# A change to a kernel

A Trainium2 kernel in raw Bass. Each change is traced through the code before it is run; then its result is given, and at the end why.

## The inputs

The reference program's inputs, by name, type and shape:

~~~text
x: float32 [128, 64, 128]
ctx_1024: float32 [128, 64, 128]
mask_BxS2_if0: int32 [128, 64]
mask_1x1xSxS2_if1: int32 [1, 1, 64, 64]
L0_attn_Wq: float32 [128, 128]
L0_attn_bq: float32 [128]
L0_attn_Wk: float32 [128, 128]
L0_attn_bk: float32 [128]
L0_attn_Wv: float32 [128, 128]
L0_attn_bv: float32 [128]
L0_attn_dist_emb: float32 [255, 8]
L0_attn_Wo: float32 [128, 128]
L0_attn_bo: float32 [128]
L0_attn_ln_gamma: float32 [128]
L0_attn_ln_beta: float32 [128]
L0_xattn_Wk: float32 [128, 128]
L0_xattn_bk: float32 [128]
L0_xattn_Wv: float32 [128, 128]
L0_xattn_bv: float32 [128]
L0_xattn_Wq: float32 [128, 128]
L0_xattn_bq: float32 [128]
L0_xattn_Woff: float32 [80, 128]
L0_xattn_boff: float32 [80]
L0_xattn_Wo: float32 [128, 128]
L0_xattn_bo: float32 [128]
L0_ffn_w1: float32 [8, 128, 64]
L0_ffn_b1: float32 [8, 64]
L0_ffn_w2: float32 [8, 64, 128]
L0_ffn_b2: float32 [8, 128]
L0_ffn_centroids: float32 [8, 128]
L0_ffn_w_route: float32 [8, 128]
L1_attn_Wq: float32 [256, 128]
L1_attn_Wkv_down: float32 [64, 128]
L1_attn_Wk_up: float32 [256, 64]
L1_attn_Wv_up: float32 [256, 64]
L1_attn_Wo: float32 [128, 256]
L1_xattn_Wq: float32 [128, 128]
L1_xattn_bq: float32 [128]
L1_xattn_Wk: float32 [128, 128]
L1_xattn_bk: float32 [128]
L1_xattn_Wv: float32 [128, 128]
L1_xattn_bv: float32 [128]
L1_xattn_Wo: float32 [128, 128]
L1_xattn_bo: float32 [128]
L1_ffn_gate_W: float32 [128, 8]
L1_ffn_gate_b: float32 [8]
L1_ffn_expert_W: float32 [8, 128, 128]
L1_ffn_expert_b: float32 [8, 128]
~~~

## The kernel

This version passes the check below. Parts that the changes do not touch are left out, as marked.

~~~python
from contextlib import ExitStack
import concourse.bass as bass
from concourse import mybir
F32 = mybir.dt.float32
F16 = mybir.dt.float16
BF16 = mybir.dt.bfloat16
I32 = mybir.dt.int32
ALU = mybir.AluOpType
ACT = mybir.ActivationFunctionType
AX = mybir.AxisListType.X
B, S, D = 128, 64, 128
P = 128
TILES = B * S // P
G = 2
PHASE = {"a0": 0, "g0": 1, "f0": 2, "a1": 2, "a2": 3, "f1": 3}
# ... lines 16 to 18 left out
H16, D8 = 16, 8
H8, D32 = 8, 32
NK = 5
HP = H16 // 2
NS = HP * NK * 2
# ... lines 24 to 26 left out
R8 = float(D8) ** -0.5
R32 = float(D32) ** -0.5
NEG = -1e9 * float(D8) ** 0.5
EPS_LN = 1e-5
QT = 4
M_SLOTS = 4
UNITS = 512
# ... lines 34 to 46 stand in the diff
    "f0_gates": 1, "f0_gatesT": 1, "f0_gated": 1,
    "f1_xT": 1, "f1_shifted": 1, "f1_exp": 1, "f1_p": 1, "f1_rank": 1,
})
for _n in ("a0i", "a0", "g0", "f0", "a1", "a2", "f1"):
    SIGNALS.update({f"{_n}_var": 1, f"{_n}_rstd": 1})
SIGNALS["out_x"] = 1
def psum_plan():
    plan = {"M": {}, "S": {}}
    for stage, g in ORDER:
        for kind, name in STAGE_USES.get(stage, ()):
            d = plan[kind]
            n = M_SLOTS if kind == "M" else 2
            before = list(d)[len(d) - n] if len(d) >= n else None
            d[(name, g)] = (len(d) % n, len(d) // n, before)
    return plan
def slots(stage):
    p = PHASE[stage[:2]]
    return range(p * G, (p + 1) * G)
# ... lines 65 to 71 stand in the diff
     ("f1_A", 2), ("f1_B", 4), ("f1_B2", 4), ("f1_C", 9), ("f1_D", 3), ("f1_E", 2)],
]
def interleave(chains):
    at = []
    for p, chain in enumerate(chains):
        total, done = sum(w for _, w in chain), 0
        for stage, w in chain:
            at.append((done / total, p, stage))
            done += w
    return [stage for _, _, stage in sorted(at)]
ORDER = [(stage, g) for stage in interleave(CHAINS) for g in slots(stage)]
STAGE_USES = {}
for _l in ("a0", "a1", "a2"):
# ... lines 85 to 94 left out
STAGE_USES["a1_L"] = [("M", "a1_lat")]
STAGE_USES.update({
    "g0_A": [("M", "g0_xT")],
    "g0_B": [("M", "g0_q"), ("M", "g0_kv")],
    "g0_C": [("M", "g0_off")],
    "g0_D": [("M", "g0_idxT")],
    "g0_E0": [("M", f"g0_eq{n}") for n in range(5)],
# ... lines 102 to 108 stand in the diff
    "f0_C": [("M", "f0_gT")],
    "f0_D": [("M", "f0_gb")],
    "f0_E": [("M", "f0_o")],
    "f1_A": [("M", "f1_xT")],
    "f1_B": [("M", "f1_gs")],
    "f1_C": [("S", "f1_y"), ("M", "f1_gT")],
    "f1_D": [("M", "f1_b")],
})
READ_BY = {"a0_scores": "a0_summed", "a1_scores": "a1_shifted", "a2_scores": "a2_shifted", "a1_lat": "a1_latent",
           "g0_xT": "g0_cT", "g0_q": "g0_qtok", "g0_kv": "g0_kv", "g0_off": "g0_pos", "g0_idxT": "g0_idxT",
           "f0_xT": "f0_xT", "f0_lg": "f0_logits", "f0_h": "f0_h", "f0_gT": "f0_gatesT", "f0_gb": "f0_gated",
           "f1_xT": "f1_xT", "f1_gs": "f1_scored", "f1_y": "f1_mixed", "f1_gT": "f1_gatesT", "f1_b": "f1_biased", "a0_xT": "a0_xT", "a1_xT": "a1_xT", "a2_xT": "a2_cT"}
for _l in ("a0", "a1", "a2"):
    READ_BY.update({f"{_l}_qk": f"{_l}_qk", f"{_l}_v": f"{_l}_v", f"{_l}_pT0": f"{_l}_probsT0", f"{_l}_pT1": f"{_l}_probsT1",
# ... lines 123 to 132 stand in the diff
    u = ap.unsqueeze(axis)
    shape = list(u.shape)
    shape[axis] = n
    return u.broadcast_to(shape)
def decoder_kernel(nc, A, out):
    tok = lambda a: a.rearrange("b s d -> (b s) d").rearrange("(t p) d -> t p d", p=P)
    x_t, ctx_t, out_t = tok(A["x"]), tok(A["ctx"]), tok(out)
    rel = nc.dram_tensor("rel_scores", [B, S, H16, S], F32, kind="Internal").ap()
    rel_t = rel.rearrange("b l h r -> (b l) (h r)").rearrange("(t p) n -> t p n", p=P)
    with ExitStack() as ctx:
        def sb(name, shape, dt=F32, c=ctx):
            return c.enter_context(nc.sbuf_tensor(name, shape, dt))
        def sem(name):
            return ctx.enter_context(nc.semaphore(name))
        psS = ctx.enter_context(nc.psum_tensor("psS", [P, 2, 2 * UNITS], F32))
        psM = ctx.enter_context(nc.psum_tensor("psM", [P, M_SLOTS, UNITS], F32))
        loaded_weights = sem("loaded_weights")
        prepared = sem("prepared")
        x4_loaded = sem("x4_loaded")
        rel_stored = sem("rel_stored")
        x_loaded = sem("x_loaded")
        c_loaded = {p: sem(f"c_loaded{p}") for p in (1, 3)}
        out_stored = sem("out_stored")
        sig = {n: sem(n) for n in SIGNALS}
# ... lines 157 to 162 stand in the diff
        W = {}
        for name, a in A.items():
            if name in ("x", "ctx") or name.startswith("rel_") or name.startswith("bc_"):
                continue
            W[name] = sb("w_" + name, list(a.shape), a.dtype)
        for name, a in A.items():
# ... lines 169 to 177 left out
        bqm = {l: sb(f"{l}_bqm", [P, 4]) for l in ("a0", "a2")}
# ... lines 179 to 181 left out
        with ExitStack() as c0:
# ... lines 183 to 189 left out
            with nc.Block() as block:
                @block.sync
                def _(sp):
                    sp.sem_inc(rel_stored, 1)
                    sp.sem_inc(out_stored, 1)
                    for name, w in W.items():
# ... lines 196 to 202 left out
                        else:
                            sp.dma_start(w[:], a).then_inc(loaded_weights, 16)
                    sp.dma_start(emb[:, 0, :], A["rel_fwd"]).then_inc(loaded_weights, 16)
                    sp.dma_start(emb[:, 1, :], A["rel_rev"]).then_inc(loaded_weights, 16)
                    sp.dma_start(m2[S:P, :], A["mask_ss"]).then_inc(loaded_weights, 16)
                @block.vector
                def _(dve):
                    steps = [0]
                    def link(ins):
                        steps[0] += 1
                        ins.then_inc(dve_step, 1)
                        dve.wait_ge(dve_step, steps[0])
# ... lines 215 to 225 left out
                    for p in range(2):
                        dve.tensor_scalar(lsel[:, p, :], W["seq_of_tile"][:, p * TILES:(p + 1) * TILES], lrow[:, 1:2],
                                          None, ALU.mult).then_inc(prepared, 1)
# ... lines 229 to 236 left out
                    dve.tensor_scalar(cn[:, :], W["centroids"][:, :], css[:, 2:3], None, ALU.mult).then_inc(prepared, 1)
# ... lines 238 to 256 left out
        with ExitStack() as c1:
            q_all = sb("q_all", [P, B * S], c=c1)
            k_all = sb("k_all", [P, B * S], c=c1)
            with ExitStack() as c2:
                x4 = sb("x_quad", [P, QT, D], c=c2)
                xT4 = sb("xT_quad", [P, QT * P], c=c2)
                with nc.Fori(0, TILES // QT) as it:
                    with nc.Block() as block:
                        @block.sync
                        def _(sp):
                            sp.dma_start(x4[:, :, :], x_t[bass.ds(it * QT, QT)].rearrange("g p d -> p g d")).then_inc(
                                x4_loaded, 16)
                        @block.tensor
                        def _(pe):
                            pe.wait_ge(x4_loaded, it * 16 + 16)
# ... lines 272 to 274 left out
                            pe.wait_ge(sig["a0_xT"], 1)
# ... lines 276 to 278 left out
                        def _(act):
                            act.wait_ge(m_full[0], 1)
                            act.copy(xT4[:, :], psM[:, 0, :]).then_inc(sig["a0_xT"], 1)
# ... lines 282 to 290 left out
            with ExitStack() as c2:
# ... lines 292 to 295 left out
                CH = 4
# ... lines 297 to 299 left out
                with nc.Fori(0, HP // 2) as it:
                    with nc.Block() as block:
# ... lines 302 to 324 left out
                        def _(act):
                            act.wait_ge(rel_stored, it * (16 * NCH) + 1)
                            for j in range(2):
                                for c in range(NCH):
                                    n = j * NCH + c
                                    act.wait_ge(k_full, n + 1)
                                    src = banks[n % 4].rearrange("p (r h l) -> p r h l", h=2, l=S)
# ... lines 332 to 335 left out
                        def _(dve):
                            for j in range(2):
                                for way in range(2):
                                    for h in range(2):
                                        dve.tensor_scalar(epair[:, j, way, h, :], emb[:, way, :],
                                                          W["head16"][:, bass.ds(it * 4 + (2 * j + h), 1)], None,
                                                          ALU.mult).then_inc(pair_ready, 1)
                            for j in range(2):
                                dve.wait_ge(k_free, (j + 1) * NCH)
                                for c in range(NCH):
                                    n = j * NCH + c
                                    dve.wait_ge(q_full, n + 1)
                                    part = rbuf[j][:, c * CH:(c + 1) * CH, :, :].rearrange("p l h r -> p (l h r)")
                                    dve.tensor_tensor(part, banks[4 + n % 4], part, ALU.add).then_inc(q_free, 1)
                        @block.sync
                        def _(sp):
                            for j in range(2):
                                for c in range(NCH // 2):
                                    sp.wait_ge(q_free, j * NCH + 2 * c + 2)
# ... lines 355 to 363 left out
        x_in = gs("x_in", [P, D], (0,))
        c_in = gs("c_in", [P, D], (1, 3))
# ... lines 366 to 379 left out
        small = gs("small", [P, 3, NS], (1, 2, 3))
# ... lines 381 to 390 left out
        kbd = [None if g // G == 1 else work[g][:, 0:1024].rearrange("p (t b h r) -> p t b h r", t=2, b=2, h=4) if g // G == 2
# ... lines 392 to 398 left out
        q_tok = hbuf
        dist = gs("dist", [P, 2, NS], (1,))
        hat = gs("hat", [P, HP * NK, 2, 2], (1,))
# ... lines 402 to 404 left out
        onehot = view(low, (1,), lambda w: w[:, :].bitcast(BF16).rearrange("p (n q) -> p n q", q=P))
        kv = view(low, (1,), lambda w: w[:, 0:UNITS])
        kvc = view(low, (1,), lambda w: w[:, UNITS:1280].bitcast(BF16).rearrange("p (c n) -> p c n", c=3))
        bigp = view(low, (1,), lambda w: w[:, :])
        table = gs("table", [P, 3, 2, UNITS], (1,), BF16)
        wts = view(mix, (1,), lambda w: w[:, 2 * P:2 * P + 2 * NS])
        lc = gs("lc", [P, 3], (1,))
        samp = gs("samp", [P, 2 * HP * NK, 32], (1,))
        def after(eng, name, g, k=None):
            per = SIGNALS[name]
            k = per if k is None else k
            g = g % G
            first = IN_FIRST_HALF.get(name, per)
            eng.wait_ge(sig[name], g * first + k if k <= first else G * first + g * (per - first) + k - first)
# ... lines 419 to 425 left out
        def fullM(eng, name, g):
            s, n, _ = plan["M"][(name, g)]
            eng.wait_ge(m_full[s], n + 1)
            return psM[:, s, :]
# ... lines 430 to 448 left out
        def tile(turn, g):
            return bass.ds(((turn + (PAIRS - g // G)) % PAIRS) * G + g % G, 1)
        all_rel = 16 * (S // 8) * HP + 1
        with nc.Block() as block:
# ... lines 453 to 470 left out
            def _(pool):
                pool.wait_ge(rel_stored, all_rel)
                for g in slots("g0"):
                    pool.memset(table[g][:], 0.0).then_inc(pool_step, 1)
            @block.sync
            def _(sp):
                sp.wait_ge(rel_stored, all_rel)
                for g in slots("a0"):
                    sp.dma_start(x_in[g][:, :], x_t[g]).then_inc(x_loaded, 16)
                for l in ("g0", "a2"):
                    p = PHASE[l]
                    for g in slots(l):
                        sp.dma_start(c_in[g][:, :], ctx_t[(PAIRS - p) * G + g % G]).then_inc(c_loaded[p], 16)
        nc.all_engine_barrier(sems_to_clear=turn_sems)
        with nc.Fori(0, TURNS) as it:
            with nc.Block() as block:
                @block.sync
# ... lines 488 to 505 stand in the diff
                        if l in x_ready:
                            after(pe, x_ready[l], g)
                        elif g % G == 0 and l == "a0":
                            pe.wait_ge(x_loaded, (it + 1) * (16 * G))
                        elif g % G == 0 and l in ("g0", "a2"):
                            pe.wait_ge(c_loaded[PHASE[l]], (it + 1) * (16 * G))
                        ps, full = takeM(pe, f"{l}_xT", g)
# ... lines 513 to 516 left out
                    def qk(l, g):
# ... lines 518 to 528 left out
                        else:
                            kin = xT[g][:, :] if l == "a0" else cT[g][:, 0:P]
                            pe.matmul(ps[:, 0:P], W[f"{l}_wq"][:, :], xT[g][:, :], start=True, stop=True)
                            mm = pe.matmul(ps[:, P:2 * P], W[f"{l}_wk"][:, :], kin, start=True, stop=True)
# ... lines 533 to 538 stand in the diff
                            for p in range(2):
                                mm = pe.matmul(ps[S * p:S * p + S, b * vk:(b + 1) * vk], vin[:, b * S:(b + 1) * S],
                                               vw[:, p * vk:(p + 1) * vk], start=True, stop=True)
                        mm.then_inc(full, 1)
                    def scores(l, g):
                        after(pe, f"{l}_masked", g)
# ... lines 545 to 592 left out
                    def sample_inputs(g):
# ... lines 594 to 616 left out
                    def spread_idx(g, hf):
                        after(pe, "g0_idxT", g)
                        for u in range(5 * hf, 5 * hf + 5):
                            ps, full = takeM(pe, f"g0_eq{u}", g)
                            for i in range(4):
                                half, n = divmod(4 * u + i, 20)
                                mm = pe.matmul(ps[:, i * P:(i + 1) * P], W["spread"][:, n * P:(n + 1) * P],
# ... lines 624 to 633 stand in the diff
                                for k in range(NK):
                                    for part in range(3):
                                        rhs = table[g][:, part, :, (b * HP + n) * 32:(b * HP + n + 1) * 32].rearrange(
                                            "p h (w d) -> p w h d", d=D8)
                                        mm = pe.matmul(ps[b * S:(b + 1) * S, k * 64:(k + 1) * 64],
                                                       onehot[g][:, (n - 4 * hf) * NK + k, b * S:(b + 1) * S], rhs,
                                                       start=(part == 0), stop=(part == 2))
# ... lines 641 to 650 left out
                    def transpose_gates(g):
                        after(pe, "f0_gates", g)
                        ps, full = takeM(pe, "f0_gT", g)
                        pe.transpose(ps[0:E, 0:P], small[g][:, 0, 0:E], ident[:, :]).then_inc(full, 1)
# ... lines 655 to 678 left out
                    def transpose_gates1(g):
                        after(pe, "f1_gates", g)
                        ps, full = takeM(pe, "f1_gT", g)
                        pe.transpose(ps[0:E, 0:P], small[g][:, 0, 0:E], ident[:, :]).then_inc(full, 1)
# ... lines 683 to 686 left out
                    run = {"g0_B": sample_inputs, "g0_C": offsets, "g0_D": transpose_idx,
                           "g0_E0": lambda g: spread_idx(g, 0), "g0_F0": lambda g: sample(g, 0),
                           "g0_E1": lambda g: spread_idx(g, 1), "g0_F1": lambda g: sample(g, 1),
                           "f0_B": router, "f0_C": transpose_gates, "f0_D": spread_gates, "f0_E": experts_out,
                           "a1_L": latent, "f1_B": scores1,
                           "f1_C": lambda g: (expert_outputs(g), transpose_gates1(g)), "f1_D": expert_bias}
                    for stage, g in ORDER:
                        l, s = stage.split("_")
                        if stage in run:
# ... lines 696 to 702 stand in the diff
                        elif stage in STAGE_USES:
                            {"B": qk, "V": values, "C": scores, "D": transpose_probs, "E": probs_values, "F": transpose_ctx,
                             "G": project}[s](l, g)
                @block.scalar
                def _(act):
                    def copy_xT(l, g):
                        ps = fullM(act, f"{l}_xT", g)
                        ins = act.copy(xT[g][:, :], ps[:, 0:P])
                        ins.then_inc(sig[f"{l}_xT"], 1)
                        if l in ("g0", "a2"):
                            act.copy(cT[g][:, 0:P], ps[:, P:2 * P]).then_inc(sig[f"{l}_cT"], 1)
                    def copy_qk(l, g):
# ... lines 715 to 718 left out
                        else:
                            for c in range(4):
                                act.activation(qm[g][:, c, :], ps[:, 0:P], ACT.Identity, bias=bqm[l][:, c:c + 1],
                                               scale=W["group4"][:, c:c + 1]).then_inc(sig[f"{l}_qk"], 1)
                            act.activation(qk_sb[g][:, 1, :], ps[:, P:2 * P], ACT.Identity,
                                           bias=W[f"{l}_bk"][:, 0:1]).then_inc(sig[f"{l}_qk"], 1)
                    def exponential(l, g):
                        n = heads_of[l][0] * S
                        after(act, f"{l}_shifted", g)
                        act.activation(probs[g][:, 0:n], probs[g][:, 0:n], ACT.Exp,
                                       scale=R32 if l == "a1" else R8).then_inc(sig[f"{l}_probs"], 1)
# ... lines 730 to 735 left out
                    def copy_ctxT(l, g):
                        ps = fullM(act, f"{l}_cT", g)
                        n = 2 if l == "a1" else 1
                        act.copy(attT[g][:, 0:n, :].rearrange("p c q -> p (c q)"), ps[:, 0:n * P]).then_inc(sig[f"{l}_ctxT"], 1)
                    def latent(g):
                        ps = fullM(act, "a1_lat", g)
                        act.copy(latT[g][:, :], ps[0:LAT, 0:P]).then_inc(sig["a1_latent"], 1)
                    def high_parts(g):
                        after(act, "g0_kv", g)
                        act.copy(kvc[g][:, 0, :], kv[g][:, :]).then_inc(sig["g0_hi"], 1)
                    def middle_parts(g):
                        after(act, "g0_rest", g)
                        act.copy(kvc[g][:, 1, :], kv[g][:, :]).then_inc(sig["g0_mid"], 1)
                    def hats(g):
                        after(act, "g0_dist", g)
                        act.activation(dist[g][:, :, :], dist[g][:, :, :], ACT.Abs).then_inc(sig["g0_hat"], 1)
                    def idxT_copy(g):
# ... lines 753 to 764 stand in the diff
                            act.copy(samp[g][:, n * 10:(n + 1) * 10, :].rearrange("p n w -> p (n w)"), ps[:, 0:NK * 64]).then_inc(
                                sig["g0_sampled"], 1)
                    def sample_exp(g):
                        after(act, "g0_shifted", g)
                        act.activation(small[g][:, 1, :], small[g][:, 1, :], ACT.Exp, scale=0.5 * R8).then_inc(sig["g0_probs"], 1)
                    def logits(g):
                        ps = fullM(act, "f0_lg", g)
                        act.copy(small[g][:, 2, 0:2 * E], ps[:, 0:2 * E]).then_inc(sig["f0_logits"], 1)
# ... lines 773 to 776 left out
                    def gate_exp(g):
                        after(act, "f0_shifted", g)
                        act.activation(small[g][:, 1, 0:E], small[g][:, 1, 0:E], ACT.Exp).then_inc(sig["f0_exp"], 1)
# ... lines 780 to 782 left out
                    def gatesT1(g):
                        ps = fullM(act, "f1_gT", g)
                        act.copy(latT[g][0:E, :], ps[0:E, 0:P]).then_inc(sig["f1_gatesT"], 1)
                    def gate1_exp(g):
                        after(act, "f1_shifted", g)
                        act.activation(small[g][:, 1, 0:E], small[g][:, 1, 0:E], ACT.Exp).then_inc(sig["f1_exp"], 1)
# ... lines 789 to 795 stand in the diff
                        run[f"{l}_A"] = [lambda g, l=l: copy_xT(l, g)]
                    for l in ("a0", "a1", "a2"):
                        for s, f in (("B", copy_qk), ("C", exponential), ("D", copy_probsT), ("F", copy_ctxT)):
                            run[f"{l}_{s}"] = [lambda g, l=l, f=f: f(l, g)]
                    for stage, g in ORDER:
                        for f in run.get(stage, ()):
                            f(g)
                @block.vector
                def _(dve):
                    steps = [0]
                    def link(ins):
                        steps[0] += 1
                        ins.then_inc(dve_step, 1)
                        dve.wait_ge(dve_step, steps[0])
                    def bc(name, n=D):
                        return W["bc_" + name][:, 0:n]
                    def values(l, g):
# ... lines 813 to 816 left out
                        for p in range(2):
                            r = slice(S * p, S * p + S)
                            src = ps[r, 0:2 * n * d].rearrange("p (b n d) -> p b n d", b=2, n=n)
# ... lines 820 to 824 left out
                            ins.then_inc(sig[f"{l}_v"], 1)
                    def shift(l, g):
# ... lines 827 to 831 left out
                        src = ps[:, 0:n]
                        if l == "a0":
                            dve.wait_ge(rel_loaded[g], 16)
                            dve.tensor_tensor(pr, src, pr, ALU.add).then_inc(sig["a0_summed"], 1)
                            after(dve, "a0_summed", g)
                            src = pr
                        if l == "a2":
                            dve.copy_predicated(src.rearrange("p (h r) -> p h r", r=S), spread(masked[:, :], 1, heads),
                                                spread(negs[:, 0:1].broadcast_to([P, heads]), 2, S)).then_inc(sig["a2_where"], 1)
                            after(dve, "a2_where", g)
                        link(dve.tensor_reduce(rmax[g][:, 0:heads], src.rearrange("p (h r) -> p h r", r=S), AX, ALU.max))
                        dve.tensor_tensor(pr3, src.rearrange("p (h r) -> p h r", r=S),
                                          spread(rmax[g][:, 0:heads], 2, S),
                                          ALU.subtract).then_inc(sig[f"{l}_shifted"], 1)
                    def masks(l, g):
                        after(dve, f"{l}_qk", g)
# ... lines 848 to 856 stand in the diff
                        o = ps[:, 0:heads * (d + 1)].rearrange("p (h d) -> p h d", h=heads)
                        link(dve.reciprocal(rmax[g][:, 0:heads].unsqueeze(2), o[:, :, d:d + 1]))
                        dve.tensor_tensor(att[g][:, 0:heads * d].rearrange("p (h d) -> p h d", h=heads), o[:, :, 0:d],
                                          spread(rmax[g][:, 0:heads], 2, d), ALU.mult).then_inc(sig[f"{l}_ctx"], 1)
# ... lines 861 to 866 left out
                    def residual(l, g):
                        ps = fullM(dve, f"{l}_o", g)
                        add = x_of[l][g][:, :] if l in ("a1", "f0") else xb[g][:, :]
                        if l in ("a0", "g0", "a2"):
                            after(dve, f"{l}_xb", g)
                        dve.tensor_tensor(hbuf[g][:, :], ps[:, 0:D], add, ALU.add).then_inc(sig[f"{l}_added"], 1)
                        after(dve, f"{l}_added", g)
                        moments("a0i" if l == "a0" else l, g)
# ... lines 875 to 887 left out
                    def sample_inputs(g):
                        ps = fullM(dve, "g0_q", g)
                        dve.tensor_scalar(qk_sb[g][:, 0, :], ps[:, 0:P], W["g0_bq"][:, 0:1], None, ALU.add).then_inc(sig["g0_qT"], 1)
                        dve.tensor_tensor(q_tok[g][:, :], ps[:, P:2 * P], bc("g0_bq"), ALU.add).then_inc(sig["g0_qtok"], 1)
                        ps = fullM(dve, "g0_kv", g)
                        dve.tensor_tensor(kv[g][:, :].rearrange("p (n w) -> p n w", n=2 * HP), ps.rearrange("p (n w) -> p n w", n=2 * HP),
                                          bc("g0_bkv", UNITS).rearrange("p (n w) -> p n w", n=2 * HP), ALU.add).then_inc(sig["g0_kv"], 1)
# ... lines 895 to 919 stand in the diff
                            link(dve.tensor_scalar(hat[g][:, :, e, :], dist[g][:, e, :].rearrange("p (n h) -> p n h", h=2),
                                                   -1.0, 1.0, ALU.mult, ALU.add))
                        hh = hat[g][:, :, :, :].rearrange("p n e h -> p (n e h)")
# ... lines 923 to 935 stand in the diff
                        link(dve.tensor_tensor(sc[:, :], sc[:, :], hh, ALU.mult))
                        sv = sc[:, :].rearrange("p (n e h) -> p n e h", e=2, h=2)
                        s1 = small[g][:, 1, :]
                        s1n = s1.rearrange("p (n h) -> p n h", h=2)
                        link(dve.tensor_tensor(s1n, sv[:, :, 0, :], sv[:, :, 1, :], ALU.add))
                        by_head = s1.rearrange("p (n k h) -> p n h k", n=HP, h=2)
                        mx = rmax[g][:, :].rearrange("p (n h) -> p n h", h=2)
                        link(dve.tensor_reduce(mx, by_head, AX, ALU.max))
                        k3 = s1.rearrange("p (n k h) -> p n k h", n=HP, h=2)
# ... lines 945 to 951 stand in the diff
                        k3 = s1.rearrange("p (n k h) -> p n k h", n=HP, h=2)
                        mx = rmax[g][:, :].rearrange("p (n h) -> p n h", h=2)
                        mxb = spread(mx, 2, NK)
                        after(dve, "g0_probs", g)
                        link(dve.tensor_reduce(mx, by_head, AX, ALU.add))
# ... lines 957 to 967 stand in the diff
                        link(dve.tensor_tensor(hbuf[g][:, :], x_f[g][:, :], x_f[g][:, :], ALU.mult))
                        dve.tensor_reduce(rstd[g][:, 0:1], hbuf[g][:, :], AX, ALU.add).then_inc(sig["f0_sq"], 1)
                    def route(g):
                        lg = small[g][:, 2, :]
# ... lines 972 to 978 left out
                        dve.tensor_scalar(small[g][:, 1, 0:E], lg[:, 16:24], lg[:, 24:25], None, ALU.subtract).then_inc(sig["f0_shifted"], 1)
                    def route_gates(g):
# ... lines 981 to 985 left out
                        dve.tensor_scalar(small[g][:, 0, 0:E], lg[:, 40:48], lg[:, 49:50], None, ALU.mult).then_inc(sig["f0_gates"], 1)
                    def gate_hidden(g):
                        ps = fullM(dve, "f0_gb", g)
                        after(dve, "f0_h", g)
                        dve.tensor_tensor(hT[g][:, :], hT[g][:, :], ps, ALU.mult).then_inc(sig["f0_gated"], 1)
                    def mixture(g):
                        ps = fullM(dve, "f1_gs", g)
                        lg = small[g][:, 2, :]
                        dve.tensor_tensor(lg[:, 0:E], ps[:, 0:E], bc("f1_gb", E), ALU.add).then_inc(sig["f1_scored"], 1)
# ... lines 995 to 997 left out
                        dve.tensor_scalar(small[g][:, 1, 0:E], lg[:, 0:E], lg[:, 8:9], None, ALU.subtract).then_inc(sig["f1_shifted"], 1)
                    def mixture_gates(g):
# ... lines 1000 to 1003 left out
                        dve.tensor_scalar(lg[:, 16:24], small[g][:, 1, 0:E], lg[:, 10:11], None, ALU.mult).then_inc(sig["f1_p"], 1)
                    def mixture_weights(g):
# ... lines 1006 to 1013 left out
                        dve.tensor_scalar(small[g][:, 0, 0:E], lg[:, 32:40], lg[:, 12:13], 0.5, ALU.mult,
                                          ALU.mult).then_inc(sig["f1_gates"], 1)
                    def mixture_out(g):
                        after(dve, "f1_gates", g)
                        ps = fullS(dve, "f1_y", g)
                        dve.tensor_tensor(probs[g][:, :].rearrange("p (e f) -> p e f", e=E), ps.rearrange("p (e f) -> p e f", e=E),
                                          spread(small[g][:, 0, 0:E], 2, D), ALU.mult).then_inc(sig["f1_mixed"], 1)
# ... lines 1021 to 1023 left out
                    def finish(g):
                        ps = fullM(dve, "f1_b", g)
                        dve.tensor_tensor(hbuf[g][:, :], ps[:, 0:D], hbuf[g][:, :], ALU.add).then_inc(sig["f1_biased"], 1)
                        after(dve, "f1_biased", g)
                        moments("f1", g)
                    def output(g):
# ... lines 1030 to 1038 stand in the diff
                           "a0_H": [inner_norm], "a0_I": [lambda g: hand_over("a0", g)],
                           "a1_H": [lambda g: hand_over("a1", g)], "a2_H": [lambda g: hand_over("a2", g)],
                           "f1_B": [mixture], "f1_B2": [mixture_gates], "f1_C": [mixture_weights, mixture_out],
                           "f1_D": [finish], "f1_E": [output]}
                    for l in ("a0", "a1", "a2"):
                        for s, f in (("C", shift), ("E", normalise), ("G", residual)):
                            run[f"{l}_{s}"] = [lambda g, l=l, f=f: f(l, g)]
# ... lines 1046 to 1051 left out
                def _(pool):
                    steps = [0]
                    def link(ins):
                        steps[0] += 1
                        ins.then_inc(pool_step, 1)
                        pool.wait_ge(pool_step, steps[0])
                    def bias_residual(l, g):
                        after(pool, f"{l}_xT", g)
                        pool.tensor_tensor(xb[g][:, :], x_of[l][g][:, :], W[f"bc_{l}_bo"][:, :], ALU.add).then_inc(sig[f"{l}_xb"], 1)
# ... lines 1061 to 1064 left out
                    def sampling_index(g):
# ... lines 1066 to 1084 left out
                        link(pool.tensor_tensor(w[1], w[1], w[0], ALU.subtract))
                        link(pool.tensor_scalar(w[1], w[1], 0.0, float(S - 2), ALU.max, ALU.min))
                        i0 = idx[g][:, :, 0:40]
                        pool.tensor_scalar(i0, w[1].rearrange("p (a n) -> p a n", a=2), -32.0, None,
                                           ALU.add).then_inc(sig["g0_idx"], 1)
                        after(pool, "g0_idx", g, 1)
# ... lines 1091 to 1096 stand in the diff
                        other = spread(p, 1, E)
                        own = spread(p, 2, E)
                        r3 = ranks[g][:, :].rearrange("p (a b) -> p a b", a=E)
                        d3 = pw[g][:, 1, 0:64].rearrange("p (a b) -> p a b", a=E)
                        e3 = pw[g][:, 0, 0:64].rearrange("p (a b) -> p a b", a=E)
                        link(pool.tensor_tensor(d3, other, own, ALU.subtract))
                        link(pool.tensor_scalar(r3, d3, 0.0, None, ALU.is_gt))
                        link(pool.tensor_scalar(e3, d3, 0.0, None, ALU.is_equal))
                        link(pool.tensor_tensor(e3, e3, W["bc_lower"][:, :].rearrange("p (a b) -> p a b", a=E), ALU.mult))
                        pool.tensor_tensor(r3, r3, e3, ALU.add).then_inc(sig["f1_rank"], 1)
                    def norm_of_x(g):
# ... lines 1108 to 1114 stand in the diff
                           "f1_D": lambda g: rsqrt("f1", g, EPS_LN)}
                    for stage, g in ORDER:
                        if stage in run:
                            run[stage](g)
            nc.all_engine_barrier(sems_to_clear=turn_sems)
        nc.sync.wait_ge(out_stored, 16 * G * TURNS + 1)
        for loaded in (x_loaded, c_loaded[1], c_loaded[3]):
            nc.sync.wait_ge(loaded, 16 * G * (TURNS + 1))
def _layout(i):
# ... lines 1124 to 1145 left out
    wv = split_heads(i["L0_xattn_Wv"].T, H16, D8).reshape(D, 2, HP, 1, D8)
# ... lines 1147 to 1218 left out
~~~

## The check

Each version is built for the chip and then run in the instruction-level simulator with its race detector on. The run must end, and the outputs must be finite and agree with the reference within bounds. A version can fail by a data race, a semaphore race, a deadlock, NaN or inf, wrong values, a read of memory that it has not written, or a refusal by the build. The simulator fills memory that was never written with NaN and refuses most reads of bytes that still belong to an earlier tile.

## Change 1, to the kernel above

~~~diff
--- before.py
+++ after.py
@@ -34,13 +34,13 @@
 SIGNALS = {}
 for _l in ("a0", "a1", "a2"):
     SIGNALS.update({
-        f"{_l}_xT": 1, f"{_l}_qk": 2 if _l == "a1" else 5, f"{_l}_masked": 8 if _l == "a1" else 4, f"{_l}_v": 2, f"{_l}_shifted": 1, f"{_l}_probs": 1,
+        f"{_l}_xT": 1, f"{_l}_qk": 2 if _l == "a1" else 5, f"{_l}_masked": 2 if _l == "a1" else 1, f"{_l}_v": 2, f"{_l}_shifted": 1, f"{_l}_probs": 1,
         f"{_l}_probsT0": 1, f"{_l}_probsT1": 1, f"{_l}_ctx": 1, f"{_l}_ctxT": 1, f"{_l}_xb": 1, f"{_l}_added": 1,
     })
 SIGNALS.update({
     "g0_cT": 1, "a2_cT": 1, "a1_latent": 1, "a0_x": 1, "a1_x": 1, "a2_x": 1, "g0_x": 1, "f0_x": 1, "f1_x": 1,
     "g0_xT": 1, "g0_qT": 1, "g0_qtok": 1, "g0_pos": 1, "g0_kv": 1, "g0_hi": 1, "g0_rest": 1, "g0_mid": 1,
-    "g0_table": 6, "g0_dist": 1, "g0_idx": 2, "g0_idxT": 1, "g0_hat": 1, "g0_onehotA": 7, "g0_onehotV": 3, "g0_added": 1, "f0_added": 1, "a0_summed": 1, "a2_where": 1, "f1_scored": 1, "f1_mixed": 1,
+    "g0_lo": 1, "g0_products": 1, "g0_weights": 1, "g0_weighted": 1, "g0_dist": 1, "g0_idx": 2, "g0_idxT": 1, "g0_hat": 1, "g0_onehot": 10, "g0_added": 1, "f0_added": 1, "a0_summed": 1, "a2_where": 1, "f1_scored": 1, "f1_mixed": 1,
     "f1_gates": 1, "f1_gatesT": 1, "f1_biased": 1, "g0_sampled": 8,
     "g0_shifted": 1, "g0_probs": 1, "g0_ctx": 1, "g0_ctxT": 1, "g0_xb": 1,
     "f0_xT": 1, "f0_sq": 1, "f0_rnorm": 1, "f0_logits": 1, "f0_h": 4, "f0_shifted": 1, "f0_exp": 1,
@@ -65,7 +65,7 @@
 CHAINS = [
     [("a0_A", 2), ("a0_B", 3), ("a0_V", 2), ("a0_C", 9), ("a0_D", 6), ("a0_E", 4), ("a0_F", 2), ("a0_G", 3), ("a0_H", 3), ("a0_I", 3)],
     [("g0_A", 2), ("g0_B", 5), ("g0_C", 2), ("g0_B2", 3), ("g0_B3", 7), ("g0_D", 3), ("g0_E0", 5), ("g0_F0", 6), ("g0_E1", 5),
-     ("g0_F1", 6), ("g0_G", 10), ("g0_G2", 10), ("g0_H", 3), ("g0_I", 2)],
+     ("g0_F1", 6), ("g0_G", 10), ("g0_G2", 6), ("g0_G3", 4), ("g0_H", 3), ("g0_I", 2)],
     [("f0_A", 3), ("f0_B", 7), ("f0_C", 4), ("f0_D", 3), ("f0_E", 4), ("f0_F", 2),
      ("a1_A", 2), ("a1_L", 2), ("a1_B", 3), ("a1_V", 2), ("a1_C", 6), ("a1_D", 4), ("a1_E", 4), ("a1_F", 2), ("a1_G", 3), ("a1_H", 2)],
     [("a2_A", 2), ("a2_B", 3), ("a2_V", 2), ("a2_C", 9), ("a2_D", 6), ("a2_E", 4), ("a2_F", 2), ("a2_G", 3), ("a2_H", 2),
@@ -102,7 +102,7 @@
     "g0_F0": [("M", f"g0_s{n}") for n in range(HP // 2)],
     "g0_E1": [("M", f"g0_eq{n}") for n in range(5, 10)],
     "g0_F1": [("M", f"g0_s{n}") for n in range(HP // 2, HP)],
-    "g0_G2": [("M", "g0_cT")],
+    "g0_G3": [("M", "g0_cT")],
     "g0_H": [("M", "g0_o")],
     "f0_A": [("M", "f0_xT")],
     "f0_B": [("M", "f0_lg"), ("M", "f0_h")],
@@ -123,10 +123,9 @@
                     f"{_l}_pv": f"{_l}_ctx"})
 for _l in ("a0", "g0", "f0", "a1", "a2"):
     READ_BY.update({f"{_l}_cT": f"{_l}_ctxT", f"{_l}_o": f"{_l}_added"})
-ONEHOT_BY = "AVAVAAVAAA"
-IN_FIRST_HALF = {"g0_sampled": 4, "g0_onehotA": ONEHOT_BY[:5].count("A"), "g0_onehotV": ONEHOT_BY[:5].count("V")}
+IN_FIRST_HALF = {"g0_sampled": 4, "g0_onehot": 5}
 for _n in range(10):
-    READ_BY[f"g0_eq{_n}"] = (f"g0_onehot{ONEHOT_BY[_n]}", ONEHOT_BY[:_n + 1].count(ONEHOT_BY[_n]))
+    READ_BY[f"g0_eq{_n}"] = ("g0_onehot", _n + 1)
 for _n in range(HP):
     READ_BY[f"g0_s{_n}"] = ("g0_sampled", _n + 1)
 def spread(ap, axis, n):
@@ -157,6 +156,7 @@
         m_full = [sem(f"m_full{i}") for i in range(M_SLOTS)]
         s_full = [sem(f"s_full{i}") for i in range(2)]
         dve_step = sem("dve_step")
+        table_filled = {g: sem(f"table_filled{g}") for g in slots("g0")}
         rel_loaded = [sem(f"rel_loaded{g}") for g in range(G)]
         pool_step = sem("pool_step")
         turn_sems = range(sig[next(iter(SIGNALS))].num, pool_step.num + 1)
@@ -488,18 +488,29 @@
                 def _(sp):
                     for g in slots("a0"):
                         sp.dma_start(probs[g][:, :], rel_t[tile(it, g)].rearrange("o p d -> (o p) d")).then_inc(rel_loaded[g], 16)
-                    for l in ("g0", "a2"):
-                        for g in slots(l):
-                            after(sp, f"{l}_cT", g)
-                            sp.dma_start(c_in[g][:, :], ctx_t[tile(it + 1, g)].rearrange("o p d -> (o p) d")).then_inc(
-                                c_loaded[PHASE[l]], 16)
-                    for g in slots("f1"):
+                    def next_context(l, g):
+                        after(sp, f"{l}_cT", g)
+                        sp.dma_start(c_in[g][:, :], ctx_t[tile(it + 1, g)].rearrange("o p d -> (o p) d")).then_inc(
+                            c_loaded[PHASE[l]], 16)
+                    def next_input(g):
+                        after(sp, "a0_x", g)
+                        sp.dma_start(x_in[g][:, :], x_t[tile(it + 1, g)].rearrange("o p d -> (o p) d")).then_inc(x_loaded, 16)
+                    def fill_table(g):
+                        after(sp, "g0_hi", g)
+                        after(sp, "g0_mid", g)
+                        after(sp, "g0_lo", g)
+                        for p in range(2):
+                            r = slice(S * p, S * p + S)
+                            sp.dma_start(table[g][r, :, p, :], kvc[g][r, :, :]).then_inc(table_filled[g], 16)
+                    def store(g):
                         after(sp, "out_x", g)
                         sp.dma_start(out_t[tile(it, g)].rearrange("o p d -> (o p) d"), x_out[g][:, :]).then_inc(
                             out_stored, 16)
-                    for g in slots("a0"):
-                        after(sp, "a0_x", g)
-                        sp.dma_start(x_in[g][:, :], x_t[tile(it + 1, g)].rearrange("o p d -> (o p) d")).then_inc(x_loaded, 16)
+                    run = {"g0_C": lambda g: next_context("g0", g), "a2_C": lambda g: next_context("a2", g),
+                           "g0_B3": fill_table, "f1_E": store, "a0_I": next_input}
+                    for stage, g in ORDER:
+                        if stage in run:
+                            run[stage](g)
                 @block.tensor
                 def _(pe):
                     def transpose_x(l, g):
@@ -533,6 +544,7 @@
                         mm.then_inc(full, 1)
                     def values(l, g):
                         vin, vw, vk = {"a0": (xT, W["a0_wv"], S), "a1": (latT, W["a1_wv"], 2 * S), "a2": (cT, W["a2_wv"], S)}[l]
+                        after(pe, {"a0": "a0_xT", "a1": "a1_latent", "a2": "a2_cT"}[l], g)
                         vin = vin[g]
                         ps, full = takeM(pe, f"{l}_v", g)
                         for b in range(2):
@@ -624,10 +636,8 @@
                                                idxT[g][:, half, :], start=True, stop=True)
                             mm.then_inc(full, 1)
                     def sample(g, hf):
-                        after(pe, "g0_table", g)
-                        upto = 5 * hf + 5
-                        after(pe, "g0_onehotA", g, ONEHOT_BY[:upto].count("A"))
-                        after(pe, "g0_onehotV", g, ONEHOT_BY[:upto].count("V"))
+                        pe.wait_ge(table_filled[g], 32)
+                        after(pe, "g0_onehot", g, 5 * hf + 5)
                         for n in range(4 * hf, 4 * hf + 4):
                             ps, full = takeM(pe, f"g0_s{n}", g)
                             for b in range(2):
@@ -696,7 +706,7 @@
                             run[stage](g)
                         elif s == "A":
                             transpose_x(l, g)
-                        elif stage == "g0_G2":
+                        elif stage == "g0_G3":
                             transpose_ctx(l, g)
                         elif stage == "g0_H":
                             project(l, g)
@@ -753,12 +763,11 @@
                         ps = fullM(act, "g0_idxT", g)
                         act.copy(idxT[g][:, :, :].rearrange("p c q -> p (c q)"), ps[0:81, 0:2 * P]).then_inc(sig["g0_idxT"], 1)
                     def onehots(g, hf):
-                        after(act, "g0_table", g)
+                        act.wait_ge(table_filled[g], 32)
                         for u in range(5 * hf, 5 * hf + 5):
-                            if ONEHOT_BY[u] == "A":
-                                ps = fullM(act, f"g0_eq{u}", g)
-                                act.activation(onehot[g][:, 4 * u - 20 * hf:4 * u - 20 * hf + 4, :].rearrange("p n q -> p (n q)"), ps,
-                                               ACT.Relu).then_inc(sig["g0_onehotA"], 1)
+                            ps = fullM(act, f"g0_eq{u}", g)
+                            act.activation(onehot[g][:, 4 * u - 20 * hf:4 * u - 20 * hf + 4, :].rearrange("p n q -> p (n q)"), ps,
+                                           ACT.Relu).then_inc(sig["g0_onehot"], 1)
                     def copy_samples(g, hf):
                         for n in range(4 * hf, 4 * hf + 4):
                             ps = fullM(act, f"g0_s{n}", g)
@@ -789,7 +798,7 @@
                     run = {"g0_B": [high_parts], "g0_B2": [middle_parts], "g0_D": [idxT_copy, hats],
                            "g0_E0": [lambda g: onehots(g, 0)], "g0_F0": [lambda g: copy_samples(g, 0)],
                            "g0_E1": [lambda g: onehots(g, 1)], "g0_F1": [lambda g: copy_samples(g, 1)],
-                           "g0_G": [sample_exp], "g0_G2": [lambda g: copy_ctxT("g0", g)],
+                           "g0_G": [sample_exp], "g0_G3": [lambda g: copy_ctxT("g0", g)],
                            "f0_B": [logits, gate_exp], "f0_C": [gatesT], "a1_L": [latent],
                            "f1_B": [gate1_exp], "f1_C": [gatesT1]}
                     for l in ("a0", "g0", "f0", "a1", "a2", "f1"):
@@ -848,9 +857,8 @@
                         for t in range(2 if l == "a1" else 1):
                             src = qk_sb[g][:, 2 + t if l == "a1" else 1, :].rearrange("p (b r) -> p b r", b=2)
                             m = W["group4"] if l == "a1" else W["within4"]
-                            for c in range(4):
-                                dve.tensor_scalar(kbd[g][:, t, :, c, :], src, m[:, c:c + 1], None,
-                                                  ALU.mult).then_inc(sig[f"{l}_masked"], 1)
+                            dve.tensor_tensor(kbd[g][:, t, :, :, :], spread(src, 2, 4),
+                                              spread(spread(m[:, :], 1, 2), 3, S), ALU.mult).then_inc(sig[f"{l}_masked"], 1)
                     def normalise(l, g):
                         heads, d = heads_of[l]
                         ps = fullM(dve, f"{l}_pv", g)
@@ -895,25 +903,13 @@
                     def subtract_high(g):
                         after(dve, "g0_hi", g)
                         dve.tensor_tensor(kv[g][:, :], kv[g][:, :], kvc[g][:, 0, :], ALU.subtract).then_inc(sig["g0_rest"], 1)
-                    def fill_table(g):
+                    def low_parts(g):
                         after(dve, "g0_mid", g)
-                        link(dve.tensor_tensor(kvc[g][:, 2, :], kv[g][:, :], kvc[g][:, 1, :], ALU.subtract))
-                        for p in range(2):
-                            r = slice(S * p, S * p + S)
-                            for part in range(3):
-                                dve.tensor_copy(table[g][r, part, p, :], kvc[g][r, part, :]).then_inc(sig["g0_table"], 1)
+                        dve.tensor_tensor(kvc[g][:, 2, :], kv[g][:, :], kvc[g][:, 1, :], ALU.subtract).then_inc(sig["g0_lo"], 1)
                     def positions(g):
                         ps = fullM(dve, "g0_off", g)
                         dve.scalar_tensor_tensor(out=pos[g][:, :], in0=ps[:, 0:NS], scalar=W["query_pos"][:, 0:1],
                                                  in1=bc("off", NS), op0=ALU.add, op1=ALU.add).then_inc(sig["g0_pos"], 1)
-                    def onehots(g, hf):
-                        if hf:
-                            after(dve, "g0_sampled", g, 4)
-                        for u in range(5 * hf, 5 * hf + 5):
-                            if ONEHOT_BY[u] == "V":
-                                ps = fullM(dve, f"g0_eq{u}", g)
-                                dve.tensor_scalar(onehot[g][:, 4 * u - 20 * hf:4 * u - 20 * hf + 4, :].rearrange("p n q -> p (n q)"), ps, 0.0,
-                                                  None, ALU.max).then_inc(sig["g0_onehotV"], 1)
                     def hat_weights(g):
                         after(dve, "g0_hat", g)
                         for e in range(2):
@@ -923,13 +919,7 @@
                         link(dve.tensor_scalar(hh, hh, 0.0, None, ALU.max))
                     def sampled_attention(g):
                         n40 = HP * NK
-                        after(dve, "g0_sampled", g)
-                        after(dve, "g0_qtok", g)
-                        sm = samp[g]
-                        kp = bigp[g][:, :].rearrange("p (n k w) -> p n k w", n=HP, k=2 * NK)
-                        kin = sm[:, :, 0:16].rearrange("p (n k) w -> p n k w", n=HP)
-                        q4 = spread(q_tok[g][:, :].rearrange("p (n w) -> p n w", n=HP), 2, 2 * NK)
-                        link(dve.tensor_tensor(kp, kin, q4, ALU.mult))
+                        after(dve, "g0_products", g)
                         sc = wts[g]
                         link(dve.tensor_reduce(sc[:, :], bigp[g][:, :].rearrange("p (n d) -> p n d", d=D8), AX, ALU.add))
                         hh = hat[g][:, :, :, :].rearrange("p n e h -> p (n e h)")
@@ -945,7 +935,7 @@
                         mxb = spread(mx, 2, NK)
                         dve.tensor_tensor(k3, k3, mxb, ALU.subtract).then_inc(sig["g0_shifted"], 1)
                     def sampled_values(g):
-                        sm, sc, s1 = samp[g], wts[g], small[g][:, 1, :]
+                        sc, s1 = wts[g], small[g][:, 1, :]
                         s1n = s1.rearrange("p (n h) -> p n h", h=2)
                         sv = sc[:, :].rearrange("p (n e h) -> p n e h", e=2, h=2)
                         by_head = s1.rearrange("p (n k h) -> p n h k", n=HP, h=2)
@@ -957,11 +947,9 @@
                         link(dve.tensor_scalar(rmax[g][:, :], rmax[g][:, :], 2.0, None, ALU.mult))
                         link(dve.reciprocal(rmax[g][:, :], rmax[g][:, :]))
                         link(dve.tensor_tensor(k3, k3, mxb, ALU.mult))
-                        link(dve.tensor_tensor(sv, hat[g][:, :, :, :],
-                                               spread(s1n, 2, 2), ALU.mult))
-                        vin = sm[:, :, 16:32].rearrange("p n (h d) -> p n h d", h=2)
-                        wv = spread(sc[:, :].rearrange("p (n h) -> p n h", h=2), 3, D8)
-                        link(dve.tensor_tensor(bigp[g][:, :].rearrange("p (n h d) -> p n h d", h=2, d=D8), vin, wv, ALU.mult))
+                        dve.tensor_tensor(sv, hat[g][:, :, :, :], spread(s1n, 2, 2), ALU.mult).then_inc(sig["g0_weights"], 1)
+                    def sum_samples(g):
+                        after(dve, "g0_weighted", g)
                         dve.tensor_reduce(att[g][:, 0:P].rearrange("p (n w) -> p n w", n=HP),
                                           bigp[g][:, :].rearrange("p (n k w) -> p n w k", n=HP, k=2 * NK), AX, ALU.add).then_inc(sig["g0_ctx"], 1)
                     def squares(g):
@@ -1030,9 +1018,9 @@
                         if g % G == 0:
                             dve.wait_ge(out_stored, it * (16 * G) + 1)
                         norm("f1", g, x_out[g][:, :]).then_inc(sig["out_x"], 1)
-                    run = {"g0_B": [sample_inputs], "g0_C": [positions], "g0_B2": [subtract_high], "g0_B3": [fill_table],
-                           "g0_D": [hat_weights], "g0_E0": [lambda g: onehots(g, 0)], "g0_E1": [lambda g: onehots(g, 1)],
-                           "g0_G": [sampled_attention], "g0_G2": [sampled_values], "g0_H": [lambda g: residual("g0", g)],
+                    run = {"g0_B": [sample_inputs], "g0_C": [positions], "g0_B2": [subtract_high], "g0_B3": [low_parts],
+                           "g0_D": [hat_weights],
+                           "g0_G": [sampled_attention], "g0_G2": [sampled_values], "g0_G3": [sum_samples], "g0_H": [lambda g: residual("g0", g)],
                            "g0_I": [lambda g: hand_over("g0", g)],
                            "f0_A": [squares], "f0_B": [route], "f0_C": [route_gates], "f0_D": [gate_hidden],
                            "f0_E": [lambda g: residual("f0", g)], "f0_F": [lambda g: hand_over("f0", g)],
@@ -1091,6 +1079,19 @@
                         pool.tensor_tensor(idx[g][:, :, 40:80], i0, i0, ALU.mult).then_inc(sig["g0_idx"], 1)
                         link(pool.tensor_tensor(dist[g][:, 0, :], w[2], w[1], ALU.subtract))
                         pool.tensor_scalar(dist[g][:, 1, :], dist[g][:, 0, :], -1.0, None, ALU.add).then_inc(sig["g0_dist"], 1)
+                    def key_products(g):
+                        after(pool, "g0_sampled", g)
+                        after(pool, "g0_qtok", g)
+                        kin = samp[g][:, :, 0:16].rearrange("p (n k) w -> p n k w", n=HP)
+                        q4 = spread(q_tok[g][:, :].rearrange("p (n w) -> p n w", n=HP), 2, 2 * NK)
+                        pool.tensor_tensor(bigp[g][:, :].rearrange("p (n k w) -> p n k w", n=HP, k=2 * NK), kin, q4,
+                                           ALU.mult).then_inc(sig["g0_products"], 1)
+                    def weigh_values(g):
+                        after(pool, "g0_weights", g)
+                        vin = samp[g][:, :, 16:32].rearrange("p n (h d) -> p n h d", h=2)
+                        wv = spread(wts[g][:, :].rearrange("p (n h) -> p n h", h=2), 3, D8)
+                        pool.tensor_tensor(bigp[g][:, :].rearrange("p (n h d) -> p n h d", h=2, d=D8), vin, wv,
+                                           ALU.mult).then_inc(sig["g0_weighted"], 1)
                     def ranks_of(g):
                         after(pool, "f1_p", g)
                         p = small[g][:, 2, 16:24]
@@ -1108,7 +1109,7 @@
                         after(pool, "f0_sq", g)
                         pool.tensor_tensor(rstd[g][:, 1:2], rstd[g][:, 0:1], mhalf[:, :], ALU.pow).then_inc(sig["f0_rnorm"], 1)
                     run = {"a0_B": lambda g: bias_residual("a0", g), "g0_B": lambda g: bias_residual("g0", g),
-                           "a2_B": lambda g: bias_residual("a2", g), "g0_C": sampling_index, "f0_A": norm_of_x, "f1_B2": ranks_of,
+                           "a2_B": lambda g: bias_residual("a2", g), "g0_C": sampling_index, "g0_G": key_products, "g0_G2": weigh_values, "f0_A": norm_of_x, "f1_B2": ranks_of,
                            "a0_G": lambda g: rsqrt("a0i", g, 1e-12), "a0_H": lambda g: rsqrt("a0", g, EPS_LN),
                            "g0_H": lambda g: rsqrt("g0", g, EPS_LN), "f0_E": lambda g: rsqrt("f0", g, EPS_LN),
                            "a1_G": lambda g: rsqrt("a1", g, EPS_LN), "a2_G": lambda g: rsqrt("a2", g, EPS_LN),
~~~

### Trace

1. Hunks in the diff's order.
- SIGNALS: `masked` drops from 8/4 to 2/1. `g0_table`, `g0_onehotA` and `g0_onehotV` go. `g0_lo`, `g0_products`, `g0_weights`, `g0_weighted` and `g0_onehot` (10) come.
- CHAINS: `g0_G2` 10 becomes `g0_G2` 6 plus `g0_G3` 4. STAGE_USES moves `g0_cT` to G3.
- READ_BY and IN_FIRST_HALF: one onehot counter, 5 in the first half.
- `table_filled[2..3]` semaphores are added.
- SP: its work is issued in ORDER, and the table is filled by DMA.
- PE: a wait in `values`; `sample` waits on `table_filled` and `g0_onehot`; the G3 dispatch.
- ACT: all ten onehots; `copy_ctxT` moves to G3.
- DVE: one masking `tensor_tensor` per t, `low_parts`, no onehots, no products, new `sum_samples`.
- Pool: `key_products` and `weigh_values`.

2. Are there enough semaphores, and are the new ones cleared? The printed SIGNALS come to 36 + 9 + 8 + 15 + 4 + 5 + 7 + 3 + 5 + 14 + 1 = 107. With about two dozen others this is below the 256 on the core, of which some are reserved. `turn_sems` runs from the first signal to `pool_step.num`, and `table_filled` is allocated before `rel_loaded` and `pool_step`. It therefore restarts at 0 each turn.

3. Masked keys. `src` is [128,2,64], and `spread(src, 2, 4)` gives [128,2,4,64]. `m[:, :]` is [128,4] if the weight has four columns, as its use with `c` in range(4) suggests; the weight's layout is left out. Spread at axis 1 gives [128,2,4], and at axis 3 gives [128,2,4,64]. The output `kbd[g][:, t, :, :, :]` is p,b,h,r = [128,2,4,64]. Three free dimensions are also used by the previous products. Increments: one for a0 and a2, two for a1, equal to SIGNALS. PE waits for the full count with `after(pe, f"{l}_masked", g)`.

4. Onehot counting. ORDER gives E0 for g=2, 3, then later E1 for g=2, 3. ACT increments to 5, 10, 15, 20. `after` with first=5, per=10: g%G=0, k=5 waits 5; g%G=1, k=5 waits 10; g%G=0, k=10 waits 10+0+5=15; g%G=1 waits 20. For eq5 of g=3, k=6 waits 10+5+1=16, the first E1 increment of g=3. All agree.

5. Can the second half overwrite onehots still being read? DVE had `after(dve, "g0_sampled", g, 4)`, and that wait went with its writer. ACT now writes everything. Before E1 it issued `copy_samples(g, 0)`, which waits on `m_full` for s0 to s3, each raised by the last matmul of that group. The matmuls of the first half have completed, so the rewrite is ordered by `ps = fullM(act, f"g0_s{n}", g)`.

6. Table DMA. `kvc[g][r, :, :]` is [64,3,512] BF16 and `table[g][r, :, p, :]` is [64,3,512] BF16, so there is no cast and dim 0 is the partition. The diagonal halves match the old copies (`table[r, part, p]`), and the other halves keep the Pool memset of the preceding block, ahead of the barrier. SP waits on `g0_hi`, `g0_mid`, `g0_lo`: all three parts are written.

7. Two DMAs share `table_filled[g]`. The Trainium skill's DMA page warns that shared counts can be met by mixed completions. Here the only waits are for 32, and the sum can reach 32 only when both have delivered all 16. No wait for 16 exists, and each g has its own semaphore. The consumers wait in the same turn, so no increment can cross the clear.

8. Does anything overwrite `kvc` while the DMA reads it? `onehot` spans 20*128 BF16 = 1280 words of `low`, covering kv (0:512) and kvc (512:1280). Its sole writer now begins with `act.wait_ge(table_filled[g], 32)`. `bigp` is written only after all eight samples, further down the chain. The next `kv` write is beyond the turn barrier.

9. Pool `key_products`. Operands: samp [128,80,16] as [128,8,10,16]; q_tok [128,8,16] spread to [128,8,10,16]; bigp the same. All are in SBUF, which is legal for Pool. It waits for `g0_sampled` in full (8) and `g0_qtok`. `bigp` aliases the onehots, but all eight samples copied means that every matmul reading them has completed. DVE waits on `g0_products` before its reduce.

10. `weigh_values`. vin is [128,80,2,8]; wts 160 becomes [128,80,2], spread to [128,80,2,8]. The earlier DVE reduce of `bigp` is linked, so it completes before `g0_weights` is raised. `wts` is finished by the instruction carrying `g0_weights`. The sum waits on `g0_weighted`. Does DVE overwrite `q_tok = hbuf` or `wts` under Pool? The g0 residual comes after `g0_ctx`, hence after both Pool reads. The removed names `sm`, `kp` and `kin` have no use left in the printed DVE code.

11. `g0_G3` routing. PE catches it by `elif stage == "g0_G3"`, ACT has `copy_ctxT` there, and DVE has `sum_samples`. The plan allocates `g0_cT` at G3. G2 no longer lies in STAGE_USES, so PE skips it. The chain weight stays 6+4=10, so the remaining stages keep their relative positions.

12. Can SP's new order stall? `next_context` at g0_C waits for cT from g0_A, and at a2_C for a2_A. `fill_table` at B3 waits on DVE's B3. `next_input` at a0_I waits on a0_x made in a0_I, and `store` at f1_E on out_x of f1_E. Every wait points to the same or an earlier place in ORDER. ACT's E0 wait needs B3, which is earlier. Pool waits at G for F1, and at G2 for DVE's G2. DVE at G waits for Pool's G, and no cycle arises: Pool(2) precedes DVE(2) and does not need DVE(3).

13. Is x_in refilled too early now that the DMA no longer sits behind the stores? PE's transpose, Pool's `xb` and DVE's `inner_norm` read it. DVE's residual waits on `a0_xb`, then leads through `inner_norm` to a0_x, so all three readers are done. `c_in` has the PE transpose as its printed reader, and cT comes from that PSUM result. The `x_loaded` wait (it+1)*32 is passed by PE before the corresponding refill, and `c_loaded` likewise. The `out_stored` wait of it*32+1 happens before this turn's stores.

14. PE `values` only gains waits: a0_xT, a1_latent and a2_cT are all existing signals raised in earlier stages. ACT's Relu from PSUM into a BF16 SBUF tile keeps its form and replaces DVE's max with 0.

15. Weighing. Every removed DVE job has a replacement with its signal. The riskiest new access is the table DMA reading `kvc` beneath the later onehots, closed by `act.wait_ge(table_filled[g], 32)` and by PE's same wait before reading the table. What remains is in omitted lines: the columns of `within4`, the body of `takeM`, and `hand_over`. Nothing printed points to a fault, so a pass is forecast.

Verdict before the run: it passes the check (chance of passing: 87 in 100).

### Result

The version passed the check.

## Why change 1 passed

A near version failed with a semaphore race:

~~~text
SemaphoreRace: Activation (I-2365) waits for semaphore $162 g0_table >= 32, which can be met by SP (I-1130) (incremented it to 16), SP (I-1131) (incremented it to 32) and also by SP (I-1135) (incremented it to 48), SP (I-1136) (incremented it to 64): on hardware the wait may pass after either.
~~~

From that version to this one (the hunks that bear on the fault; one other is left out):

~~~diff
--- before.py
+++ after.py
@@ -41,5 +41,5 @@
     "g0_cT": 1, "a2_cT": 1, "a1_latent": 1, "a0_x": 1, "a1_x": 1, "a2_x": 1, "g0_x": 1, "f0_x": 1, "f1_x": 1,
     "g0_xT": 1, "g0_qT": 1, "g0_qtok": 1, "g0_pos": 1, "g0_kv": 1, "g0_hi": 1, "g0_rest": 1, "g0_mid": 1,
-    "g0_lo": 1, "g0_table": 32, "g0_products": 1, "g0_weights": 1, "g0_weighted": 1, "g0_dist": 1, "g0_idx": 2, "g0_idxT": 1, "g0_hat": 1, "g0_onehot": 10, "g0_added": 1, "f0_added": 1, "a0_summed": 1, "a2_where": 1, "f1_scored": 1, "f1_mixed": 1,
+    "g0_lo": 1, "g0_products": 1, "g0_weights": 1, "g0_weighted": 1, "g0_dist": 1, "g0_idx": 2, "g0_idxT": 1, "g0_hat": 1, "g0_onehot": 10, "g0_added": 1, "f0_added": 1, "a0_summed": 1, "a2_where": 1, "f1_scored": 1, "f1_mixed": 1,
     "f1_gates": 1, "f1_gatesT": 1, "f1_biased": 1, "g0_sampled": 8,
     "g0_shifted": 1, "g0_probs": 1, "g0_ctx": 1, "g0_ctxT": 1, "g0_xb": 1,
@@ -157,4 +157,5 @@
         s_full = [sem(f"s_full{i}") for i in range(2)]
         dve_step = sem("dve_step")
+        table_filled = {g: sem(f"table_filled{g}") for g in slots("g0")}
         rel_loaded = [sem(f"rel_loaded{g}") for g in range(G)]
         pool_step = sem("pool_step")
@@ -501,5 +502,5 @@
                         for p in range(2):
                             r = slice(S * p, S * p + S)
-                            sp.dma_start(table[g][r, :, p, :], kvc[g][r, :, :]).then_inc(sig["g0_table"], 16)
+                            sp.dma_start(table[g][r, :, p, :], kvc[g][r, :, :]).then_inc(table_filled[g], 16)
                     def store(g):
                         after(sp, "out_x", g)
@@ -635,5 +637,5 @@
                             mm.then_inc(full, 1)
                     def sample(g, hf):
-                        after(pe, "g0_table", g)
+                        pe.wait_ge(table_filled[g], 32)
                         after(pe, "g0_onehot", g, 5 * hf + 5)
                         for n in range(4 * hf, 4 * hf + 4):
@@ -762,5 +764,5 @@
                         act.copy(idxT[g][:, :, :].rearrange("p c q -> p (c q)"), ps[0:81, 0:2 * P]).then_inc(sig["g0_idxT"], 1)
                     def onehots(g, hf):
-                        after(act, "g0_table", g)
+                        act.wait_ge(table_filled[g], 32)
                         for u in range(5 * hf, 5 * hf + 5):
                             ps = fullM(act, f"g0_eq{u}", g)
~~~

The place most easily broken is the table fill. It is now made by two DMAs per tile, `sp.dma_start(table[g][r, :, p, :], kvc[g][r, :, :])`. ACT and PE must both see it finished: `onehot` overlays `kvc` in `low`, and the sampling matmuls read `table`.

The near version let both tiles count on one semaphore, `.then_inc(sig["g0_table"], 16)`. The first tile's wait was for 32. The message says SP I-1130 and I-1131 (to 16 and 32) could meet it, and so could I-1135 and I-1136 (to 48 and 64). The latter are the second tile's two fills: only the fills count on `g0_table`, two per tile, and SP issues the first tile's two before them. The DMA page of the Trainium skill gives the rule: a DMA's 16 counts come from engines that finish independently, so with two DMAs in flight on one semaphore a later one can fill the count of an earlier one. ACT could then overwrite `kvc` while a fill still reads it, or PE could read an unfinished table; that harm was not run.

This version has `table_filled = {g: sem(f"table_filled{g}") for g in slots("g0")}`. Each semaphore receives 2 × 16 = 32 per turn, and both readers wait for exactly 32, so only that tile's two complete fills can meet the wait. The semaphores are created between the first signal and `pool_step`, so `sems_to_clear=turn_sems` likely covers them, and each turn starts at 0.

The trace in hindsight. The forecast was right. Step 7 decided it: own semaphore per tile, and a wait for the whole 32. Step 8 named the overwrite that this wait prevents.

Step 13 is false in "`c_in` has the PE transpose as its printed reader": the transpose calls are left out; the `c_loaded` wait and the `takeM` call around them are printed. Its account of the readers of `x_in` rests on the same left-out lines, on `x_of` and on the body of `inner_norm`, which is left out too.

Step 3 relied on the unseen layout of `within4`, and step 12 on `hand_over` raising `a0_x`. The pass settles these for the simulator, along with the new SP order; it settles nothing about the chip.

To carry over. When engine copies counted on a shared signal become DMAs, check whether another tile's DMA can be in flight on the same semaphore; a wait for the full count of all DMAs that tile's own semaphore receives is safe, while a partial count of a shared one is safe only if each increment it leaves out is ordered after the wait or after the increments it counts.
